# A change to a kernel

A Trainium2 kernel in raw Bass. Each change is traced through the code before it is run; then its result is given, and at the end why.

## The inputs

From the reference program:

~~~python
kernel_name = 'mk_conv_preact_d2_conv_nhwc128_f325e6'
~~~

The reference program's inputs, by name, type and shape:

~~~text
x: float32 [8, 32, 128, 128]
L0_conv_weight_real: float32 [32, 32, 128, 65]
L0_conv_weight_imag: float32 [32, 32, 128, 65]
L1_conv_norm1_w: float32 [1]
L1_conv_norm1_b: float32 [1]
L1_conv_Kcw: float32 [1, 32, 32, 17, 2]
L1_conv_Ksw: float32 [32, 1]
L1_conv_Qcw: float32 [1, 32, 32, 17, 2]
L1_conv_Qsw: float32 [32, 1]
L1_conv_Vcw: float32 [1, 32, 32, 17, 2]
L1_conv_Vsw: float32 [32, 1]
L1_conv_Pcw: float32 [32, 1, 64, 33, 2]
L1_conv_Psw: float32 [1, 32]
L1_conv_attn_w: float32 [1]
L1_conv_attn_b: float32 [1]
L1_conv_norm2_w: float32 [1]
L1_conv_norm2_b: float32 [1]
L1_conv_m0cw: float32 [1, 1, 64, 33, 2]
L1_conv_m0sw: float32 [1, 1]
L1_conv_m1cw: float32 [1, 1, 64, 33, 2]
L1_conv_m1sw: float32 [1, 1]
L1_conv_mon_w: float32 [1]
L1_conv_mon_b: float32 [1]
~~~

## The kernel

This version passes the check below. Parts that the changes do not touch are left out, as marked.

~~~python
from contextlib import ExitStack
import numpy as np
import concourse.bass as bass
from concourse import mybir
F32 = mybir.dt.float32
ALU = mybir.AluOpType
ACT = mybir.ActivationFunctionType
AX = mybir.AxisListType
B, T, N = 8, 32, 128
NH = 32
P = 128
NIMG = B * T
# ... lines 13 to 16 left out
JT = 9
CH = B
# ... lines 19 to 21 left out
PIX = N * N
EPS = 1e-5
# ... lines 24 to 27 left out
ROW_HF = np.array([QUARTERS[g][k] for g in range(4) for c in range(2) for k in range(KQ)])
# ... lines 29 to 38 left out
def shape_constants():
# ... lines 40 to 70 left out
    cov0 = np.where(ROW_HF == 0, 0.0, 1.0)[:, None] * np.ones((1, P))
    energy0 = cov0 * np.where(ROW_HF == -32, 0.5, 1.0)[:, None]
# ... lines 73 to 94 left out
        ("twos", np.full((P, P), 2.0)), ("mask", np.tile(np.eye(KQ), (P // KQ, 1))),
# ... lines 96 to 152 left out
def done(s, steps, by=1):
    return by * steps + begins(s)
def build(nc, x, w_all, consts, cat, weights, wat, out):
# ... lines 156 to 175 left out
    def free_all(eng):
        for s in pending:
            eng.sem_inc(s, START[s.name])
# ... lines 179 to 192 left out
    with whole:
        def keep(name, cols):
            return whole.enter_context(nc.sbuf_tensor(name, [P, cols], F32))
        cst = keep("cst", consts.shape[1])
        def K(name, lo=0, hi=P):
            a, n = cat[name]
            return cst[lo:hi, a:a + n]
        ps = [whole.enter_context(nc.psum_tensor(f"bank{i}", [P, 512], F32)) for i in range(8)]
        small = keep("small", wat["q_r"][0])
        coef, g_r, g_i = keep("coef", 2 * MF * NH), keep("g_r", NH * JT), keep("g_i", NH * JT)
# ... lines 203 to 206 left out
        def SM(name):
            return W(name, small, 0)
        gn_scale = keep("gn_scale", B)
        gn_shift = keep("gn_shift", B)
        early = ExitStack()
        qk = early.enter_context(nc.sbuf_tensor("qk", [P, vp_base - qk_base], F32))
        def linker(eng, link):
            count = [0]
            def run(ins):
                count[0] += 1
                ins.then_inc(link, 1)
                eng.wait_ge(link, count[0])
# ... lines 219 to 224 stand in the diff
            link(nc.vector.tensor_tensor(tmp, tmp, v, ALU.mult))
            link(nc.vector.tensor_scalar(tmp, tmp, -0.5, 1.5, ALU.mult, ALU.add))
            link(nc.vector.tensor_tensor(r, r, tmp, ALU.mult))
        with ExitStack() as st:
            def sb(name, cols):
                return st.enter_context(nc.sbuf_tensor(name, [P, cols], F32))
# ... lines 231 to 239 left out
            cols, grp, tmp = sb("s0_cols", 16), sb("s0_grp", 16), sb("s0_tmp", 8)
            const_in, col_ps, tot_ps, tot_sb = sem("const_in"), sem("s0_col_ps"), sem("s0_tot_ps"), sem("s0_tot_sb")
            x_in, summed = sem("s0_x_in", 8), sem("s0_summed", 8, 1)
            squared = sem("s0_squared", 8)
            lk, lk_w, col_sb, grp_ps, var_ready, root_ready = (
                sem("s0_" + n) for n in ("link", "link_w", "col_sb", "grp_ps", "var_ready", "root_ready"))
            with nc.Block() as block:
# ... lines 247 to 261 left out
                def _(act):
# ... lines 263 to 267 left out
                    act.wait_ge(var_ready, 1)
                    nc.scalar.activation(gn_scale[:, :], grp[:, 8:16], ACT.Sqrt).then_inc(root_ready, 1)
                @block.vector
                def _(dve):
                    tt, ts, stt = nc.vector.tensor_tensor, nc.vector.tensor_scalar, nc.vector.scalar_tensor_tensor
                    link_w = linker(dve, lk_w)
                    v3 = lambda t: t.rearrange("p (f n) -> p f n", n=NH)
                    bc = lambda name: SM(name).unsqueeze(1).broadcast_to([P, MF, NH])
# ... lines 276 to 279 left out
                    for c, op in (("r", ALU.add), ("i", ALU.subtract)):
                        z = VP("v_" + c)[:, 0:NH]
                        link_w(tt(z, z, VP("vrev_" + c), op))
                        link_w(ts(z, z, 0.5, None, ALU.mult))
# ... lines 284 to 289 left out
                    link_w(ts(c4[:, :, 0], h_r, K("is_re"), None, ALU.mult))
# ... lines 291 to 294 left out
                    dve.wait_ge(tot_ps, 1)
                    link = linker(dve, lk)
                    dve.wait_ge(tot_ps, 1)
# ... lines 298 to 304 left out
                    mean, var = grp[:, 0:8], grp[:, 8:16]
# ... lines 306 to 311 left out
                def _(pe):
# ... lines 313 to 316 left out
                            last = nc.tensor.matmul(ps[0][32 * q:32 * q + 32, :], K("ones")[:, 0:32], t[:, 512 * (q % 2):512 * (q % 2) + 512],
                                                    start=start, stop=stop, tile_position=(0, 32 * q))
# ... lines 319 to 327 left out
                    pe.wait_ge(summed[7], done(summed, T // 8))
                    pe.sem_inc(tot_ps, 1)
# ... lines 330 to 333 left out
                            last = nc.tensor.matmul(ps[2 + q][:, k:k + 1], tot[rows, k * N:(k + 1) * N], K("ident")[rows, 32 * q:32 * q + 1],
                                                    start=True, stop=True, tile_position=(32 * q, 0))
# ... lines 336 to 339 left out
        with ExitStack() as st:
            def sb(name, cols):
                return st.enter_context(nc.sbuf_tensor(name, [P, cols], F32))
# ... lines 343 to 363 left out
            with nc.Block() as block:
                @block.sync
                def _(sp):
# ... lines 367 to 379 left out
                    for n in range(4):
                        sp.wait_ge(stored[n], done(stored, T // 4, 128))
                @block.gpsimd
                def _(pool):
                    free_all(pool)
                    with pool.Fori(0, T // 4) as i:
                        for n in range(4):
# ... lines 387 to 389 left out
                            pool.sem_inc(edge_begun, 1)
# ... lines 391 to 429 left out
                def _(act):
# ... lines 431 to 436 left out
                    def odd(i, u):
                        act.wait_ge(*prev2(edge, i, u, 4))
                        for h in range(2):
# ... lines 440 to 442 left out
                            nc.scalar.copy(turned[u][:, h, 1], ps[6 + h][:, 0:ND]).then_inc(odd_sb[h][u], 1)
# ... lines 444 to 490 left out
        with ExitStack() as st:
            def sb(name, cols):
                return st.enter_context(nc.sbuf_tensor(name, [P, cols], F32))
# ... lines 494 to 513 left out
            sym_r, sym_i, tmp = (sb("s2_" + n, NH * JT) for n in ("sym_r", "sym_i", "tmp"))
            def QK(name):
                return W(name, qk, qk_base)
            with nc.Block() as block:
                @block.sync
                def _(sp):
# ... lines 520 to 534 left out
                    with sp.Fori(1, STEPS // 2) as i:
                        for u in range(2):
                            for done in (made_act, made_dve):
                                sp.wait_ge(done[GROUPS - 1], 2 * i + u - 1)
# ... lines 539 to 541 left out
                def _(pool):
                    free_all(pool)
                    nc.gpsimd.memset(mov[:, :], 0.0).then_inc(cleared, 1)
                    with pool.Fori(0, STEPS // 2) as i:
                        for u in range(2):
# ... lines 547 to 552 left out
                            pool.sem_inc(res_free[u], 1)
# ... lines 554 to 567 left out
                def make(eng, copy, scale, f, done, i, u, g):
# ... lines 569 to 575 left out
                    scale(mv[p0 + 32:p0 + 64, :, f, 1, :, js], rv[u][p0:p0 + 32, :, :, js], -1.0).then_inc(done[g], 1)
                def group(g):
                    return ps[g][:, 0:32 * GJ].rearrange("p (j f a b) -> p f a b j", f=2, a=2, b=B)
                def copy_plus(i, u, g):
# ... lines 580 to 582 left out
                    nc.scalar.copy(plus[g][:, :].rearrange("p (a b j) -> p a b j", a=2, b=B), group(g)[:, 0]).then_inc(plus_sb[g], 1)
# ... lines 584 to 626 left out
                def _(dve):
                    link = linker(dve, lk)
                    tt, ts = nc.vector.tensor_tensor, nc.vector.tensor_scalar
# ... lines 630 to 656 left out
        with ExitStack() as st:
            def sb(name, cols):
                return st.enter_context(nc.sbuf_tensor(name, [P, cols], F32))
# ... lines 660 to 666 left out
            grp, tmp = sb("s3_grp", 512), sb("s3_tmp", 256)
# ... lines 668 to 670 left out
            zeroed, tot_ps, lk, var_ready, root_ready = (sem("s3_" + n) for n in ("zeroed", "tot_ps", "link", "var_ready", "root_ready"))
            with nc.Block() as block:
# ... lines 673 to 692 left out
                def _(pe):
# ... lines 694 to 716 left out
                    for h in range(2):
                        pe.wait_ge(added[h][0], done(added[h], T // 2))
                        pe.wait_ge(added[h][1], done(added[h], T // 2))
                    pe.wait_ge(summed, done(summed, T))
                    pe.wait_ge(sqsummed, done(sqsummed, T))
                    for k in range(2):
                        nc.tensor.matmul(ps[4 + k][:, :], K("ones"), acc[:, k * 512:(k + 1) * 512], start=True, stop=True)
                        last = nc.tensor.matmul(ps[6 + k][:, :], K("ones"), acq[:, k * 512:(k + 1) * 512], start=True, stop=True)
                    last.then_inc(tot_ps, 1)
                @block.scalar
                def _(act):
                    def halves(i, u):
                        for h in range(2):
                            act.wait_ge(*now(col_ps[h], i, u))
                            act.wait_ge(*prev2(row_ps[h], i, u))
                            nc.scalar.copy(half[u][h][:, :], ps[2 * u + h][:, :]).then_inc(col_sb[h][u], 1)
# ... lines 733 to 745 left out
                    for u in range(2):
                        act.wait_ge(stored[u], done(stored, T // 2, 16))
                    act.wait_ge(var_ready, 1)
                    nc.scalar.activation(gn2_scale[:, :], grp[:, 256:512], ACT.Sqrt).then_inc(root_ready, 1)
                @block.vector
                def _(dve):
# ... lines 752 to 770 left out
                    dve.wait_ge(tot_ps, 1)
# ... lines 772 to 776 left out
                    mean, var = grp[:, 0:256], grp[:, 256:512]
# ... lines 778 to 787 left out
        img_sum, img_sumsq = keep("img_sum", NIMG), keep("img_sumsq", NIMG)
# ... lines 789 to 795 left out
        def images(tile, i, u, lo=0, hi=B):
# ... lines 797 to 814 left out
        def copy_rows(eng, copy, scale, i, u, h, rf, row_ps, row_sb, col_ps):
# ... lines 816 to 822 left out
            copy(turned[:, :, :, 1, :], v[:, :, :, 0, :]).then_inc(row_sb[h], 1)
        with ExitStack() as st:
            def sb(name, cols):
                return st.enter_context(nc.sbuf_tensor(name, [P, cols], F32))
# ... lines 827 to 921 left out
        with ExitStack() as st:
            def sb(name, cols):
                return st.enter_context(nc.sbuf_tensor(name, [P, cols], F32))
            mean, ex2, r, r_tmp = (sb("s5_" + n, 2) for n in ("mean", "ex2", "r", "r_tmp"))
# ... lines 926 to 934 left out
            stat_ps, var_ready, root_ready, lk, lkp, padded, r_spread, r_ps = (
# ... lines 936 to 951 left out
            with nc.Block() as block:
# ... lines 953 to 957 left out
                def _(pe):
# ... lines 959 to 966 left out
                    nc.tensor.matmul(ps[0][:, 0:NIMG], K("ones"), r_diag[:, :], start=True, stop=True).then_inc(r_ps, 1)
# ... lines 968 to 1002 left out
                def _(act):
                    nc.scalar.copy(LU3[0:64, :, :], U3[0:64, 0:17:2, :]).then_inc(packed, 1)
                    act.wait_ge(var_ready, 1)
                    nc.scalar.activation(r[:, :], ex2[:, :], ACT.Sqrt).then_inc(root_ready, 1)
                    nc.scalar.copy(LU3[64:128, 0:8, :], U3[0:64, 1:17:2, :]).then_inc(packed, 1)
# ... lines 1008 to 1028 left out
                def _(pool):
# ... lines 1030 to 1037 left out
                    pool.sem_inc(padded, 1)
                @block.vector
                def _(dve):
                    link = linker(dve, lk)
                    tt, ts = nc.vector.tensor_tensor, nc.vector.tensor_scalar
                    link(nc.vector.memset(img_sum[:, :], 0.0))
                    nc.vector.tensor_scalar_mul(img_sum[0:1, :], spec_u[0:1, 0:NIMG], float(PIX)).then_inc(means_in, 1)
# ... lines 1045 to 1051 left out
                    for gb in range(2):
                        ts(r_diag[:, gb * P:(gb + 1) * P], K("ident"), r[:, gb:gb + 1], None, ALU.mult).then_inc(r_spread, 1)
                    dve.wait_ge(sym_ps, 1)
                    ts(O3[:, MF - 1, :], ps[2][:, 0:NIMG], 1.0 / 128, None, ALU.mult).then_inc(weighted, 1)
# ... lines 1056 to 1063 left out
                    dve.sem_inc(low_ready, 1)
# ... lines 1065 to 1092 left out
                    dve.wait_ge(taken, done(taken, TU))
# ... lines 1094 to 1103 left out
                    dve.sem_inc(shifted, 1)
# ... lines 1105 to 1109 left out
                    dve.sem_inc(turned_probs, 1)
# ... lines 1111 to 1128 left out
                    dve.sem_inc(mix_ready, 1)
# ... lines 1130 to 1133 left out
                        link(nc.vector.scalar_tensor_tensor(m, m, r[:, gb:gb + 1], K("ident"), ALU.mult, ALU.add))
        turned.close()
        end_stage()
        with ExitStack() as st:
            def sb(name, cols):
                return st.enter_context(nc.sbuf_tensor(name, [P, cols], F32))
# ... lines 1140 to 1148 left out
            col = [sb(f"s6_col{g}", P) for g in range(2)]
# ... lines 1150 to 1170 left out
            with nc.Block() as block:
                @block.gpsimd
                def _(pool):
# ... lines 1174 to 1188 left out
                    with pool.Fori(1, MF) as f:
                        for g in range(2):
# ... lines 1191 to 1193 left out
                            pool.sem_inc(prepared, 1)
                            prepare(f, g)
                @block.tensor
                def _(pe):
                    def apply_h(i, u, g, pair):
# ... lines 1199 to 1202 left out
                        pe.sem_inc(pair_begun, 1)
# ... lines 1204 to 1228 left out
                    def turn_back(i, u, g):
                        pe.wait_ge(*this(flat_sb[g], i, u))
                        pe.wait_ge(spec_sb[1 - g], i + g + begins(spec_sb))
                        nc.tensor.matmul(ps[7][:, g * P:(g + 1) * P], flat[g][:, :], K("ident"), start=True, stop=True).then_inc(turned_ps[g], 1)
# ... lines 1233 to 1260 left out
                def _(act):
                    def copy_flat(i, u, g):
                        act.wait_ge(*this(out_ps[g], i, u))
                        act.wait_ge(*so_far(turned_ps[g], i, u))
                        nc.scalar.copy(flat[g][:, :], ps[6][:, g * P:(g + 1) * P]).then_inc(flat_sb[g], 1)
                    def copy_spec(i, u, g):
                        act.wait_ge(*this(turned_ps[g], i, u))
                        nc.scalar.copy(spec_o[:, bass.ds((U * i + u) * NIMG + g * P, P)], ps[7][:, g * P:(g + 1) * P]).then_inc(spec_sb[g], 1)
# ... lines 1269 to 1289 left out
        conv_var = keep("conv_var", NIMG)
        conv = spec_u
        with ExitStack() as st:
            def sb(name, cols):
                return st.enter_context(nc.sbuf_tensor(name, [P, cols], F32))
# ... lines 1295 to 1300 left out
            g_in, t_ps, t_sb, y_ps, y_sb, j_ps, pr_sb, c_sb, sq_sb, e_ps = (
                sem("s8_" + n, 2, s) for n, s in (("g_in", 0), ("t_ps", 1), ("t_sb", 1), ("y_ps", 1), ("y_sb", 1), ("j_ps", 1),
# ... lines 1303 to 1307 left out
            with nc.Block() as block:
# ... lines 1309 to 1320 left out
                def _(pe):
# ... lines 1322 to 1325 left out
                            last = nc.tensor.matmul(ps[u][:, g * P:(g + 1) * P], gs[u][:, g * P:(g + 1) * P], K("ident"),
                                                    start=True, stop=True)
                        last.then_inc(t_ps[u], 1)
                    def mix(i, u):
# ... lines 1330 to 1334 left out
                        last.then_inc(y_ps[u], 1)
# ... lines 1336 to 1339 left out
                    def energy(i, u, first=False):
                        pe.wait_ge(*now(sq_sb, i, u))
                        nc.tensor.matmul(E, K("twos"), sq[u][:, :], start=first, stop=False).then_inc(e_ps[u], 1)
# ... lines 1343 to 1362 left out
                        last = nc.tensor.matmul(ps[7][0:1, NIMG + g * P:NIMG + (g + 1) * P], mix_const[:, g:g + 1], K("ident"),
                                                start=True, stop=True)
# ... lines 1365 to 1369 left out
                    nc.tensor.matmul(E, K("energy0"), sq[0][:, :], start=False, stop=True).then_inc(e0_ps, 1)
                @block.scalar
                def _(act):
                    def copy_turned(i, u):
                        act.wait_ge(*now(t_ps, i, u))
                        act.wait_ge(*prev2(y_ps, i, u))
                        nc.scalar.copy(gt[u][:, :], ps[u][:, 0:NIMG]).then_inc(t_sb[u], 1)
# ... lines 1377 to 1394 left out
                def _(dve):
# ... lines 1396 to 1398 left out
                    def total(i, u, f, attention):
                        dve.wait_ge(*now(y_ps, i, u))
# ... lines 1401 to 1403 left out
                        nc.vector.tensor_scalar(pr[u][:, :], ys[u][:, :], SM("m0_r")[:, f], None, ALU.mult).then_inc(pr_sb[u], 1)
# ... lines 1405 to 1423 left out
                    nc.vector.memset(img_sum[:, :], 0.0).then_inc(sum_sb, 1)
                    dve.wait_ge(sum_sb, 1)
                    nc.vector.tensor_tensor(img_sum[0:1, :], ps[7][0:1, NIMG:2 * NIMG], ys[0][0:1, :], ALU.add).then_inc(sum_sb, 1)
# ... lines 1427 to 1449 left out
        def copy_half(i, u, h, half, bank, inv_ps, half_sb, out_ps):
# ... lines 1451 to 1453 left out
            nc.scalar.copy(half[:, :], bank[:, :]).then_inc(half_sb[h][u], 1)
        with ExitStack() as st:
            def sb(name, cols):
                return st.enter_context(nc.sbuf_tensor(name, [P, cols], F32))
# ... lines 1458 to 1464 left out
            by_image = half[:, :].rearrange("p (y n) -> p n y", n=P)
            PAIRS = P // CH // 2
            chunk_ready, zeroed = sem("s9_chunk_ready", 2), sem("s9_zeroed")
            inv_ps, half_sb, y_ps, y_sb = ([sem(f"s9_{n}{h}_", 2, 1) for h in range(2)] for n in ("inv_ps", "half_sb", "y_ps", "y_sb"))
# ... lines 1469 to 1472 left out
            with nc.Block() as block:
                @block.sync
                def _(sp):
# ... lines 1476 to 1483 left out
                    for u in range(2):
                        sp.wait_ge(stored[u], done(stored, 2 * PAIRS, 64))
# ... lines 1486 to 1499 left out
                def _(pe):
# ... lines 1501 to 1504 left out
                    def pixels(g, i, k, u):
                        pe.wait_ge(*now(g_in, i, u, 16))
                        for h in range(2):
# ... lines 1508 to 1513 left out
                            last.then_inc(y_ps[h][u], 1)
# ... lines 1515 to 1523 left out
                def halves(eng, copy, i, k, u, h):
                    eng.wait_ge(*now(inv_ps[h], i, u))
                    copy(by_image[:, bass.ds(8 * k + 4 * h, 4), :], ps[2 * u + h][:, :].rearrange("p (n y) -> p n y", n=4)).then_inc(half_sb[h][u], 1)
                @block.scalar
                def _(act):
                    def out_pixels(g, i, k, u, more):
                        act.wait_ge(*now(y_ps[0], i, u))
                        act.wait_ge(*prev2(stored, i, u, 64))
                        nc.scalar.activation(y[u][:, 0:512], ps[4 + 2 * u][:, :], ACT.Identity, bias=mix_const[:, g:g + 1]).then_inc(y_sb[0][u], 1)
                        if more:
                            act.wait_ge(*now(y_ps[1], i, u))
# ... lines 1535 to 1539 left out
                    for g in range(2):
# ... lines 1541 to 1544 left out
                        with act.Fori(0, PAIRS) as i:
                            for u in range(2):
                                halves(act, nc.scalar.copy, i + PAIRS * g, 2 * i + u, u, 0)
# ... lines 1548 to 1553 left out
                def _(dve):
                    for g in range(2):
                        if g:
                            for u in range(2):
                                dve.wait_ge(y_ps[1][u], PAIRS + 1)
                                dve.sem_inc(group_done, 1)
# ... lines 1560 to 1562 left out
                        with dve.Fori(0, PAIRS) as i:
                            for u in range(2):
                                n = i + PAIRS * g
                                dve.wait_ge(*now(y_ps[1], n, u))
# ... lines 1567 to 1569 left out
                                nc.vector.tensor_reduce(sums[:, bass.ds(2 * i + u + 16 * g, 1)], sq, AX.X, ALU.add).then_inc(reduced, 1)
                    dve.wait_ge(reduced, done(reduced, 4 * PAIRS))
                    nc.vector.tensor_reduce(total[:, :], sums[:, :].rearrange("p (g k) -> p g k", g=2), AX.X, ALU.add).then_inc(reduced, 1)
                    dve.wait_ge(reduced, done(reduced, 4 * PAIRS + 1))
# ... lines 1574 to 1582 stand in the diff
        conv1_3 = conv1[:, :].rearrange("p (n f) -> p n f", f=MF)
        def conv1_of(i, u, lo=0, hi=B):
            return conv1[:, :].rearrange("p (b t f) -> p t b f", b=B, t=T)[:, bass.ds(2 * i + u, 1), lo:hi, :].rearrange("p o b f -> p (o b) f")
# ... lines 1586 to 1592 left out
        with ExitStack() as st:
            def sb(name, cols):
                return st.enter_context(nc.sbuf_tensor("s10_" + name, [P, cols], F32))
            def lsem(n, k=None, starts=0):
                return sem("s10_" + n, k, starts)
# ... lines 1598 to 1606 left out
            y_in, chunk_scaled, chunk_ready = lsem("y_in", 2), lsem("chunk_scaled", 2), lsem("chunk_ready", 2)
            inv_ps, half_sb, out_ps, taken, v_ready = ([lsem(f"{n}{h}_", 2, s) for h in range(2)] for n, s in (
                ("inv_ps", 1), ("half_sb", 0), ("out_ps", 1), ("taken", 1), ("v_ready", 0)))
            row_ps, col_ps = ([lsem(f"{n}{h}_", 2, s) for h in range(2)] for n, s in (("row_ps", 0), ("col_ps", 1)))
            spec_done = lsem("spec_done", 2, 1)
            multiplied, energy_ready = lsem("multiplied", 2), lsem("energy_ready", 2)
            conv_ready, summed = lsem("conv_ready", 2), lsem("summed", 2, 1)
            crossed, y_scaled, scales_ready = lsem("crossed", 2), lsem("y_scaled", 2, 1), lsem("scales_ready")
            chunk_begun, scale_begun, conv_begun, energy_begun = (lsem(n) for n in ("chunk_begun", "scale_begun", "conv_begun", "energy_begun"))
            row_sb = lsem("row_sb", 2, 1)
# ... lines 1617 to 1622 stand in the diff
                def _(sp):
                    with sp.Fori(0, NT) as i:
                        for u in range(2):
                            sp.wait_ge(*prev2(taken[1], i, u))
                            sp.dma_start(yin[u][:, :], laid_channel(y_d, 2 * i + u)).then_inc(y_in[u], 16)
                @block.gpsimd
                def _(pool):
                    free_all(pool)
# ... lines 1631 to 1637 stand in the diff
                        nc.gpsimd.tensor_tensor(ch3[u][:, 0:MF, :].rearrange("p f n -> p n f"), images(conv[:, :], i, u),
                                                per_image(conv_scale[:, :], i, u).unsqueeze(2).broadcast_to([P, CH, MF]), ALU.mult
                                                ).then_inc(chunk_scaled[u], 1)
                        pool.wait_ge(*now(chunk_scaled, i, u))
                        nc.gpsimd.tensor_copy(ch3[u][0:1, 0, :], per_image(const[0:1, :], i, u)).then_inc(chunk_ready[u], 1)
                    def scale_y(i, u):
                        pool.wait_ge(*now(y_in, i, u, 16))
                        pool.sem_inc(scale_begun, 1)
                        by_image = yin[u][:, :].rearrange("y (n w) -> y n w", n=CH)
                        nc.gpsimd.tensor_tensor(by_image, by_image, per_image(y_scale[:, :], i, u).unsqueeze(2).broadcast_to([P, CH, N]),
                                                ALU.mult).then_inc(y_scaled[u], 1)
                    def filtered(i, u):
# ... lines 1650 to 1652 left out
                        pool.sem_inc(conv_begun, 1)
# ... lines 1654 to 1656 left out
                        pool.sem_inc(energy_begun, 1)
# ... lines 1658 to 1664 left out
                            filtered(i, u)
                            scale_y(i + 1, u)
                    for u in range(2):
# ... lines 1668 to 1675 stand in the diff
                                         prev(taken[h], i, u), inv_ps)
                    def inv_cols(i, u):
                        for h in range(2):
# ... lines 1679 to 1699 left out
                    turn(NT - 1, True)
                @block.scalar
                def _(act):
# ... lines 1703 to 1708 stand in the diff
                    def gelu(i, u):
                        for h in range(2):
                            act.wait_ge(*now(taken[h], i, u))
                            w = slice(512 * h, 512 * h + 512)
# ... lines 1713 to 1716 left out
                    def turn(i, last):
                        for u in range(2):
# ... lines 1719 to 1721 left out
                            copy_rows(act, nc.scalar.copy, nc.scalar.mul, i, u, 1, rf[u], row_ps, row_sb, col_ps)
# ... lines 1723 to 1731 left out
                    for u in range(2):
                        act.wait_ge(m_stored[u], done(m_stored, NT, 16))
                @block.vector
                def _(dve):
# ... lines 1736 to 1764 stand in the diff
                        for h in range(2):
                            dve.wait_ge(*now(out_ps[h], i, u))
                            w = slice(512 * h, 512 * h + 512)
                            tt(v[u][:, w], ps[6 + h][:, :], yin[u][:, w], ALU.add).then_inc(taken[h][u], 1)
                    def spectrum(i, u):
                        for h in range(2):
                            dve.wait_ge(*now(col_ps[h], i, u))
                            four = slice(4 * h * MF, (4 * h + 4) * MF)
# ... lines 1773 to 1777 left out
                            ts(per_image(img_sum[0:1, :], i, u, 4 * h, 4 * h + 4), x[0:1, 0, :, 0], float(PIX), None, ALU.mult)
                        last.then_inc(multiplied[u], 1)
                    def correlate(i, u):
                        pd = prod[u][:, :].rearrange("p (a n f) -> p a n f", a=2, f=MF)
                        dve.wait_ge(*now(conv_ready, i, u))
                        for h in range(2):
                            x = ps[4 + h][:, 0:8 * MF].rearrange("r (n a f) -> r a n f", n=4, a=2)
                            tt(pd[:, 1, 4 * h:4 * h + 4], conv1_of(i, u, 4 * h, 4 * h + 4), x[:, 0], ALU.mult).then_inc(crossed[u], 1)
                            dve.sem_inc(spec_done[h], 1)
                    def sums(i, u):
                        dve.wait_ge(*now(squared, i, u))
                        nc.vector.tensor_reduce(per_image(img_sumsq[:, :], i, u), sq[:, :].rearrange("y (n w) -> y n w", n=CH), AX.X,
                                                ALU.add).then_inc(reduced, 1)
                    def spectrum_sums(i, u):
# ... lines 1792 to 1794 left out
                        nc.vector.tensor_reduce(images(esum[:, :], i, u).rearrange("p n a -> p a n"), pd[:, :, :, 1:MF], AX.X, ALU.add)
                        nc.vector.tensor_copy(per_image(cross0[:, :], i, u), pd[:, 1, :, 0]).then_inc(summed[u], 1)
# ... lines 1797 to 1806 left out
                    link(nc.vector.memset(img_sum[:, :], 0.0))
# ... lines 1808 to 1812 left out
        with ExitStack() as st:
            def sb(name, cols):
                return st.enter_context(nc.sbuf_tensor("s11_" + name, [P, cols], F32))
            def lsem(n, k=None, starts=0):
                return sem("s11_" + n, k, starts)
            names = ("x", "m", "y")
            tin = {n: [sb(f"{n}{k}", CW) for k in range(4)] for n in names}
            res = [sb(f"res{u}", CW) for u in range(2)]
            half = [[sb(f"half{u}{h}", 512) for h in range(2)] for u in range(2)]
# ... lines 1822 to 1828 stand in the diff
            chunk_scaled, chunk_ready = lsem("chunk_scaled", 2), lsem("chunk_ready", 2)
            inv_ps, half_sb, out_ps, taken = ([lsem(f"{n}{h}_", 2, 1) for h in range(2)] for n in ("inv_ps", "half_sb", "out_ps", "taken"))
            herm_ps, herm_sb, tot_ps, var_ready, root_ready, lk, zeroed, const_ready = (
                lsem(n) for n in ("herm_ps", "herm_sb", "tot_ps", "var_ready", "root_ready", "link", "zeroed", "const_ready"))
            chunk_begun = lsem("chunk_begun")
            src = {"m": m_d, "y": y_d, "x": x1_d}
            with nc.Block() as block:
# ... lines 1836 to 1846 left out
                @block.gpsimd
                def _(pool):
                    free_all(pool)
# ... lines 1850 to 1856 stand in the diff
                        nc.gpsimd.tensor_tensor(ch3[u][:, :, 0:MF], conv1_of(i, u),
                                                per_image(conv_scale[:, :], i, u).unsqueeze(2).broadcast_to([P, CH, MF]), ALU.mult
                                                ).then_inc(chunk_scaled[u], 1)
                        pool.wait_ge(*now(chunk_scaled, i, u))
                        nc.gpsimd.tensor_copy(ch3[u][0:1, :, 0], per_image(const[0:1, :], i, u)).then_inc(chunk_ready[u], 1)
                    prepare(0, 0)
                    prepare(0, 1)
                    with pool.Fori(1, NT) as i:
                        for u in range(2):
                            prepare(i, u)
# ... lines 1867 to 1879 stand in the diff
                                         prev2(half_sb[h], i, u), inv_ps)
                    def turn(i, last):
                        for u in range(2):
# ... lines 1883 to 1891 left out
                def _(act):
                    act.wait_ge(herm_ps, 1)
                    nc.scalar.activation(herm_sq[:, :], ps[2][:, 0:NIMG], ACT.Square).then_inc(herm_sb, 1)
# ... lines 1895 to 1900 stand in the diff
                    def scale_y(i, n):
                        act.wait_ge(t_in["y"][n], 16 * (i + 1))
                        for b in range(CH):
                            w = slice(b * N, (b + 1) * N)
                            last = nc.scalar.activation(tin["y"][n][:, w], tin["y"][n][:, w], ACT.Copy,
                                                        scale=a_scale[:, bass.ds(4 * i + n + T * b, 1)])
# ... lines 1907 to 1920 left out
                    for u in range(2):
                        act.wait_ge(stored[u], done(stored, NT, 16))
                @block.vector
                def _(dve):
# ... lines 1925 to 1953 stand in the diff
                            dve.wait_ge(*now(y_scaled, i2, u))
                            dve.wait_ge(*prev2(stored, i2, u, 16))
                            for h in range(2):
                                dve.wait_ge(*now(out_ps[h], i2, u))
                                w = slice(512 * h, 512 * h + 512)
                                tt(res[u][:, w], ps[4 + 2 * u + h][:, :], tin["y"][n][:, w], ALU.add).then_inc(y_added[h][u], 1)
                                dve.sem_inc(taken[h][u], 1)
# ... lines 1961 to 1963 left out
                            for b in range(CH):
                                w = slice(b * N, (b + 1) * N)
                                last = stt(res[u][:, w], tin["m"][n][:, w], m_scale[:, bass.ds(4 * i + n + T * b, 1)], res[u][:, w],
# ... lines 1967 to 1987 left out
~~~

## The check

Each version is built for the chip and then run in the instruction-level simulator with its race detector on. The run must end, and the outputs must be finite and agree with the reference within bounds. A version can fail by a data race, a semaphore race, a deadlock, NaN or inf, wrong values, a read of memory that it has not written, or a refusal by the build. The simulator fills memory that was never written with NaN and refuses most reads of bytes that still belong to an earlier tile. The race detector takes semaphore waits and drains, with what follows from them, as order. Queue order serves between TensorE's matmuls and transposes, except in the row-tile case below; on another engine it does not order a compute instruction's write after an earlier compute instruction's read, whatever the distance. It also counts as data races, when nothing orders them, two engines on one PSUM bank and 32-partition quadrant, reads included; two matmuls from different row tiles of one tiling mode into one bank and quadrant; and two Pool instructions in which different Q7 cores both read or both write the same 16 partitions, the cores being counted from each operand's start partition. A wait on an engine's compute instruction covers its earlier compute instructions. Most reads of SBUF or PSUM bytes last written under another tensor's name are refused, padding included.

## Change 1, to the kernel above

~~~diff
--- before.py
+++ after.py
@@ -219,6 +219,8 @@
             return run
         def inv_std(dve, link, v, r, tmp, var_ready, root_ready, n):
             nc.vector.tensor_scalar(v, v, 0.0, EPS, ALU.max, ALU.add).then_inc(var_ready, 1)
+            refined_root(dve, link, v, r, tmp, root_ready, n)
+        def refined_root(dve, link, v, r, tmp, root_ready, n):
             dve.wait_ge(root_ready, n)
             link(nc.vector.reciprocal(r, r))
             link(nc.vector.tensor_tensor(tmp, r, r, ALU.mult))
@@ -1574,9 +1576,21 @@
                     for g in range(2):
                         nc.vector.tensor_scalar(img_sumsq[:, g * P:(g + 1) * P], K("ident"), total[:, g:g + 1], None, ALU.mult)
         end_stage()
-        alpha, a_scale, a_shift, conv_scale, const, y_scale = (
-            keep(n, NIMG) for n in ("alpha", "a_scale", "a_shift", "conv_scale", "const", "y_scale"))
-        mean, var, root, tmp, tmp2 = (keep("img_" + n, NIMG) for n in ("mean", "var", "root", "tmp", "tmp2"))
+        a_scale, conv_scale, const, y_scale = (keep(n, NIMG) for n in ("a_scale", "conv_scale", "const", "y_scale"))
+        alpha, a_col, a_shift, c_col, const_col, y_col, mean, var, root, tmp, tmp2, conv_tot = (keep("img_" + n, 2) for n in (
+            "alpha", "a_col", "a_shift", "c_col", "const_col", "y_col", "mean", "var", "root", "tmp", "tmp2", "conv_tot"))
+        spread = [keep(f"spread{k}", NIMG) for k in range(3)]
+        def on_diagonal(k, col, done):
+            for g in range(2):
+                nc.vector.tensor_scalar(spread[k][:, g * P:(g + 1) * P], K("ident"), col[:, g:g + 1], None, ALU.mult).then_inc(done, 1)
+        def by_image(out, tile, ones, start=True, stop=True):
+            for g in range(2):
+                last = nc.tensor.matmul(out[:, g:g + 1], tile[:, g * P:(g + 1) * P], ones, start=start, stop=stop)
+            return last
+        def as_row(out, col):
+            for g in range(2):
+                last = nc.tensor.matmul(out[0:1, g * P:(g + 1) * P], col[:, g:g + 1], K("ident"), start=True, stop=True)
+            return last
         esum = keep("esum", 2 * NIMG)
         cross0 = keep("cross0", NIMG)
         conv1 = spec_o
@@ -1617,6 +1631,8 @@
             squared, reduced, zeroed = lsem("squared"), lsem("reduced", None, 1), lsem("zeroed")
             m_stored = lsem("m_stored", 2, 16)
             tot_ps, var_ready, root_ready, lk = (lsem(n) for n in ("tot_ps", "var_ready", "root_ready", "link"))
+            a_spread, y_spread, conv_spread, row_known = (lsem(n) for n in ("a_spread", "y_spread", "conv_spread", "row_known"))
+            a_ps, y_ps, const_ps, conv_ps = (lsem(n) for n in ("a_ps", "y_ps", "const_ps", "conv_ps"))
             MR, MI = SM("m1_r"), SM("m1_i")
             with nc.Block() as block:
                 @block.sync
@@ -1631,7 +1647,7 @@
                     for t in chunk:
                         nc.gpsimd.memset(t[:, :], 0.0).then_inc(zeroed, 1)
                     pool.wait_ge(zeroed, 2)
-                    pool.wait_ge(scales_ready, 1)
+                    pool.wait_ge(scales_ready, 3)
                     def prepare(i, u):
                         pool.wait_ge(*prev2(inv_ps[1], i, u))
                         pool.sem_inc(chunk_begun, 1)
@@ -1668,8 +1684,17 @@
                         filtered(NT - 1, u)
                 @block.tensor
                 def _(pe):
-                    nc.tensor.matmul(ps[0][:, 0:NIMG], K("ones"), img_sum[:, :], start=True, stop=True)
-                    nc.tensor.matmul(ps[0][:, NIMG:2 * NIMG], K("ones"), img_sumsq[:, :], start=True, stop=True).then_inc(tot_ps, 1)
+                    by_image(ps[0][:, 0:2], img_sum, K("ones")[:, 0:1])
+                    by_image(ps[0][:, 2:4], img_sumsq, K("ones")[:, 0:1])
+                    by_image(ps[0][:, 4:6], conv_var, K("ident")[:, 0:1]).then_inc(tot_ps, 1)
+                    pe.wait_ge(a_spread, 2)
+                    nc.tensor.matmul(ps[1][:, 0:NIMG], K("ones"), spread[0][:, :], start=True, stop=True).then_inc(a_ps, 1)
+                    pe.wait_ge(y_spread, 2)
+                    nc.tensor.matmul(ps[2][:, 0:NIMG], K("ones"), spread[1][:, :], start=True, stop=True).then_inc(y_ps, 1)
+                    pe.wait_ge(row_known, 1)
+                    as_row(ps[3], const_col).then_inc(const_ps, 1)
+                    pe.wait_ge(conv_spread, 2)
+                    nc.tensor.matmul(ps[5][:, 0:NIMG], K("ones"), spread[2][:, :], start=True, stop=True).then_inc(conv_ps, 1)
                     def inv_rows(i, u):
                         for h in range(2):
                             inverse_rows(pe, i, u, h, lambda n: ch3[u][:, :, n], now(chunk_ready, i, u), ps[6 + h],
@@ -1703,6 +1728,12 @@
                     for n, t in enumerate((var, tmp2, tmp2)):
                         act.wait_ge(var_ready, n + 1)
                         nc.scalar.activation(root[:, :], t[:, :], ACT.Sqrt).then_inc(root_ready, 1)
+                    act.wait_ge(y_ps, 1)
+                    nc.scalar.copy(y_scale[:, :], ps[2][:, 0:NIMG]).then_inc(scales_ready, 1)
+                    act.wait_ge(const_ps, 1)
+                    nc.scalar.copy(const[0:1, :], ps[3][0:1, 0:NIMG]).then_inc(scales_ready, 1)
+                    act.wait_ge(a_ps, 1)
+                    nc.scalar.copy(a_scale[:, :], ps[1][:, 0:NIMG])
                     def halves(i, u):
                         for h in range(2):
                             copy_half(i, u, h, half[u][h], ps[6 + h], inv_ps, half_sb, out_ps)
@@ -1736,29 +1767,35 @@
                     tt, ts, stt = nc.vector.tensor_tensor, nc.vector.tensor_scalar, nc.vector.scalar_tensor_tensor
                     link = linker(dve, lk)
                     dve.wait_ge(tot_ps, 1)
-                    link(ts(mean[:, :], ps[0][:, 0:NIMG], 1.0 / PIX, None, ALU.mult))
-                    link(ts(var[:, :], ps[0][:, NIMG:2 * NIMG], 1.0 / PIX, None, ALU.mult))
+                    link(ts(mean[:, :], ps[0][:, 0:2], 1.0 / PIX, None, ALU.mult))
+                    link(ts(var[:, :], ps[0][:, 2:4], 1.0 / PIX, None, ALU.mult))
+                    link(nc.vector.tensor_copy(conv_tot[:, :], ps[0][:, 4:6]))
                     link(tt(tmp[:, :], mean[:, :], mean[:, :], ALU.mult))
                     link(tt(var[:, :], var[:, :], tmp[:, :], ALU.subtract))
                     inv_std(dve, link, var[:, :], root[:, :], tmp[:, :], var_ready, root_ready, 1)
-                    link(ts(a_scale[:, :], root[:, :], SM("attn_w"), None, ALU.mult))
-                    link(tt(a_shift[:, :], mean[:, :], a_scale[:, :], ALU.mult))
+                    link(ts(a_col[:, :], root[:, :], SM("attn_w"), None, ALU.mult))
+                    on_diagonal(0, a_col, a_spread)
+                    link(tt(a_shift[:, :], mean[:, :], a_col[:, :], ALU.mult))
                     link(ts(a_shift[:, :], a_shift[:, :], -1.0, SM("attn_b"), ALU.mult, ALU.add))
                     link(ts(var[:, :], var[:, :], -EPS, None, ALU.add))
-                    link(tt(tmp2[:, :], a_scale[:, :], a_scale[:, :], ALU.mult))
+                    link(tt(tmp2[:, :], a_col[:, :], a_col[:, :], ALU.mult))
                     link(tt(tmp2[:, :], tmp2[:, :], var[:, :], ALU.mult))
                     inv_std(dve, link, tmp2[:, :], root[:, :], tmp[:, :], var_ready, root_ready, 2)
-                    link(tt(alpha[:, :], a_scale[:, :], root[:, :], ALU.mult))
+                    link(tt(alpha[:, :], a_col[:, :], root[:, :], ALU.mult))
                     link(ts(alpha[:, :], alpha[:, :], SM("norm2_w"), None, ALU.mult))
-                    link(tt(const[:, :], mean[:, :], alpha[:, :], ALU.mult))
-                    link(ts(const[:, :], const[:, :], -1.0, SM("norm2_b"), ALU.mult, ALU.add))
-                    link(ts(const[:, :], const[:, :], SM("m0sw"), None, ALU.mult))
-                    link(ts(y_scale[:, :], alpha[:, :], SM("m0sw"), None, ALU.mult))
+                    link(ts(y_col[:, :], alpha[:, :], SM("m0sw"), None, ALU.mult))
                     link(tt(tmp2[:, :], alpha[:, :], alpha[:, :], ALU.mult))
-                    link(tt(tmp2[:, :], tmp2[:, :], conv_var[:, :], ALU.mult))
-                    inv_std(dve, link, tmp2[:, :], root[:, :], tmp[:, :], var_ready, root_ready, 3)
-                    link(tt(conv_scale[:, :], alpha[:, :], root[:, :], ALU.mult))
-                    dve.sem_inc(scales_ready, 1)
+                    link(tt(tmp2[:, :], tmp2[:, :], conv_tot[:, :], ALU.mult))
+                    nc.vector.tensor_scalar(tmp2[:, :], tmp2[:, :], 0.0, EPS, ALU.max, ALU.add).then_inc(var_ready, 1)
+                    on_diagonal(1, y_col, y_spread)
+                    link(tt(const_col[:, :], mean[:, :], alpha[:, :], ALU.mult))
+                    link(ts(const_col[:, :], const_col[:, :], -1.0, SM("norm2_b"), ALU.mult, ALU.add))
+                    ts(const_col[:, :], const_col[:, :], SM("m0sw"), None, ALU.mult).then_inc(row_known, 1)
+                    refined_root(dve, link, tmp2[:, :], root[:, :], tmp[:, :], root_ready, 3)
+                    link(tt(c_col[:, :], alpha[:, :], root[:, :], ALU.mult))
+                    on_diagonal(2, c_col, conv_spread)
+                    dve.wait_ge(conv_ps, 1)
+                    nc.vector.tensor_copy(conv_scale[:, :], ps[5][:, 0:NIMG]).then_inc(scales_ready, 1)
                     def layer_input(i, u):
                         dve.wait_ge(*now(y_scaled, i, u))
                         dve.wait_ge(*prev2(m_stored, i, u, 16))
@@ -1822,7 +1859,10 @@
             chunk = [sb(f"chunk{u}", 64 * CH) for u in range(2)]
             ch3 = [c[:, :].rearrange("p (n f) -> p n f", f=64) for c in chunk]
             herm_sq = sb("herm_sq", NIMG)
-            m_scale, energy, cov = (sb(n, NIMG) for n in ("m_scale", "energy", "cov"))
+            m_scale = sb("m_scale", NIMG)
+            energy, cov, m_col = (sb(n, 2) for n in ("energy", "cov", "m_col"))
+            m_spread, conv_spread, row_known, m_ps, conv_ps, const_ps = (
+                lsem(n) for n in ("m_spread", "conv_spread", "row_known", "m_ps", "conv_ps", "const_ps"))
             t_in = {n: lsem(f"{n}_in", 4) for n in names}
             stored, finished = lsem("stored", 2, 16), lsem("finished", 2, 1)
             y_scaled, y_added, m_added = lsem("y_scaled", 2), [lsem(f"y_added{h}_", 2) for h in range(2)], lsem("m_added", 2)
@@ -1850,7 +1890,7 @@
                     for t in chunk:
                         nc.gpsimd.memset(t[:, :], 0.0).then_inc(zeroed, 1)
                     pool.wait_ge(zeroed, 2)
-                    pool.wait_ge(const_ready, 1)
+                    pool.wait_ge(const_ready, 3)
                     def prepare(i, u):
                         pool.wait_ge(*prev2(inv_ps[1], i, u))
                         pool.sem_inc(chunk_begun, 1)
@@ -1867,13 +1907,23 @@
                 @block.tensor
                 def _(pe):
                     nc.tensor.matmul(ps[2][:, 0:NIMG], K("herm"), conv1_3[:, :, 0], start=True, stop=True).then_inc(herm_ps, 1)
-                    nc.tensor.matmul(ps[0][:, 0:NIMG], K("ones"), img_sum[:, :], start=True, stop=True)
-                    nc.tensor.matmul(ps[0][:, NIMG:2 * NIMG], K("ones"), img_sumsq[:, :], start=True, stop=True)
-                    nc.tensor.matmul(ps[3][:, 0:NIMG], K("twos"), esum[:, NIMG:2 * NIMG], start=True, stop=False)
-                    nc.tensor.matmul(ps[3][:, 0:NIMG], K("cov0"), cross0[:, :], start=False, stop=True)
-                    nc.tensor.matmul(ps[1][:, 0:NIMG], K("twos"), esum[:, 0:NIMG], start=True, stop=False)
+                    by_image(ps[0][:, 0:2], img_sum, K("ones")[:, 0:1])
+                    by_image(ps[0][:, 2:4], img_sumsq, K("ones")[:, 0:1])
+                    def two_sums(out, first, first_row, second, second_row):
+                        for g in range(2):
+                            images = slice(g * P, (g + 1) * P)
+                            nc.tensor.matmul(out[:, g:g + 1], first[:, images], first_row, start=True, stop=False)
+                            last = nc.tensor.matmul(out[:, g:g + 1], second[:, images], second_row, start=False, stop=True)
+                        return last
+                    two_sums(ps[3], esum[:, NIMG:2 * NIMG], K("twos")[:, 0:1], cross0, K("cov0")[:, 0:1])
                     pe.wait_ge(herm_sb, 1)
-                    nc.tensor.matmul(ps[1][:, 0:NIMG], K("energy0"), herm_sq[:, :], start=False, stop=True).then_inc(tot_ps, 1)
+                    two_sums(ps[1], esum[:, 0:NIMG], K("twos")[:, 0:1], herm_sq, K("energy0")[:, 0:1]).then_inc(tot_ps, 1)
+                    pe.wait_ge(m_spread, 2)
+                    nc.tensor.matmul(ps[4][:, 0:NIMG], K("ones"), spread[0][:, :], start=True, stop=True).then_inc(m_ps, 1)
+                    pe.wait_ge(conv_spread, 2)
+                    nc.tensor.matmul(ps[6][:, 0:NIMG], K("ones"), spread[1][:, :], start=True, stop=True).then_inc(conv_ps, 1)
+                    pe.wait_ge(row_known, 1)
+                    as_row(ps[5], const_col).then_inc(const_ps, 1)
                     def rows(i, u):
                         for h in range(2):
                             inverse_rows(pe, i, u, h, lambda n: ch3[u][:, n, :], now(chunk_ready, i, u), ps[2 * u + h],
@@ -1895,6 +1945,10 @@
                     for n in range(2):
                         act.wait_ge(var_ready, n + 1)
                         nc.scalar.activation(root[:, :], var[:, :], ACT.Sqrt).then_inc(root_ready, 1)
+                    act.wait_ge(m_ps, 1)
+                    nc.scalar.copy(m_scale[:, :], ps[4][:, 0:NIMG]).then_inc(const_ready, 1)
+                    act.wait_ge(const_ps, 1)
+                    nc.scalar.copy(const[0:1, :], ps[5][0:1, 0:NIMG]).then_inc(const_ready, 1)
                     def halves(i, u):
                         for h in range(2):
                             copy_half(i, u, h, half[u][h], ps[2 * u + h], inv_ps, half_sb, out_ps)
@@ -1925,29 +1979,33 @@
                     tt, ts, stt = nc.vector.tensor_tensor, nc.vector.tensor_scalar, nc.vector.scalar_tensor_tensor
                     link = linker(dve, lk)
                     dve.wait_ge(tot_ps, 1)
-                    link(nc.vector.tensor_copy(energy[:, :], ps[1][:, 0:NIMG]))
-                    link(nc.vector.tensor_copy(cov[:, :], ps[3][:, 0:NIMG]))
+                    link(nc.vector.tensor_copy(energy[:, :], ps[1][:, 0:2]))
+                    link(nc.vector.tensor_copy(cov[:, :], ps[3][:, 0:2]))
                     link(nc.vector.tensor_copy(var[:, :], energy[:, :]))
                     inv_std(dve, link, var[:, :], root[:, :], tmp[:, :], var_ready, root_ready, 1)
-                    link(nc.vector.tensor_copy(conv_scale[:, :], root[:, :]))
-                    link(ts(mean[:, :], ps[0][:, 0:NIMG], 1.0 / PIX, None, ALU.mult))
-                    link(ts(var[:, :], ps[0][:, NIMG:2 * NIMG], 1.0 / PIX, None, ALU.mult))
+                    link(nc.vector.tensor_copy(c_col[:, :], root[:, :]))
+                    link(ts(mean[:, :], ps[0][:, 0:2], 1.0 / PIX, None, ALU.mult))
+                    link(ts(var[:, :], ps[0][:, 2:4], 1.0 / PIX, None, ALU.mult))
                     link(tt(tmp[:, :], mean[:, :], mean[:, :], ALU.mult))
                     link(tt(var[:, :], var[:, :], tmp[:, :], ALU.subtract))
-                    link(tt(cov[:, :], cov[:, :], conv_scale[:, :], ALU.mult))
+                    link(tt(cov[:, :], cov[:, :], c_col[:, :], ALU.mult))
                     link(ts(cov[:, :], cov[:, :], 2.0, None, ALU.mult))
                     link(stt(var[:, :], var[:, :], SM("m1sw"), cov[:, :], ALU.mult, ALU.add))
-                    link(tt(energy[:, :], energy[:, :], conv_scale[:, :], ALU.mult))
-                    link(tt(energy[:, :], energy[:, :], conv_scale[:, :], ALU.mult))
+                    link(tt(energy[:, :], energy[:, :], c_col[:, :], ALU.mult))
+                    link(tt(energy[:, :], energy[:, :], c_col[:, :], ALU.mult))
                     link(stt(var[:, :], var[:, :], SM("m1sw"), energy[:, :], ALU.mult, ALU.add))
                     inv_std(dve, link, var[:, :], root[:, :], tmp[:, :], var_ready, root_ready, 2)
                     link(ts(root[:, :], root[:, :], SM("mon_w"), None, ALU.mult))
-                    link(tt(conv_scale[:, :], conv_scale[:, :], root[:, :], ALU.mult))
-                    link(ts(m_scale[:, :], root[:, :], SM("m1sw"), None, ALU.mult))
-                    link(tt(tmp[:, :], mean[:, :], m_scale[:, :], ALU.mult))
+                    link(ts(m_col[:, :], root[:, :], SM("m1sw"), None, ALU.mult))
+                    on_diagonal(0, m_col, m_spread)
+                    link(tt(c_col[:, :], c_col[:, :], root[:, :], ALU.mult))
+                    on_diagonal(1, c_col, conv_spread)
+                    link(tt(tmp[:, :], mean[:, :], m_col[:, :], ALU.mult))
                     link(tt(tmp[:, :], a_shift[:, :], tmp[:, :], ALU.subtract))
-                    link(ts(const[:, :], tmp[:, :], SM("mon_b"), None, ALU.add))
-                    dve.sem_inc(const_ready, 1)
+                    ts(const_col[:, :], tmp[:, :], SM("mon_b"), None, ALU.add).then_inc(row_known, 1)
+                    dve.wait_ge(conv_ps, 1)
+                    nc.vector.tensor_copy(conv_scale[:, :], ps[6][:, 0:NIMG]).then_inc(const_ready, 1)
+                    dve.wait_ge(const_ready, 3)
                     with dve.Fori(0, T // 4) as i:
                         for n in range(4):
                             u, i2 = n % 2, 2 * i + n // 2
~~~

### Trace

1. Hunks in order.
 - `inv_std` is split: the first instruction stays, the rest becomes `refined_root`.
 - Keeps: seven 256-column tiles leave (`alpha`, `a_shift`, `mean`, `var`, `root`, `tmp`, `tmp2`). Twelve 2-column tiles and three 256-column `spread` tiles enter, with helpers `on_diagonal`, `by_image`, `as_row`.
 - Stage 10: eight semaphores; Pool waits `scales_ready` 3; PE uses `ps[0]` columns 0 to 5 and `ps[1]`, `ps[2]`, `ps[3]`, `ps[5]`; ACT copies `y_scale`, `const[0:1]`, `a_scale`; DVE works on columns and copies `conv_scale`.
 - Stage 11: six semaphores; Pool waits `const_ready` 3; PE adds `two_sums` and banks 4, 5, 6; ACT copies `m_scale` and `const`; DVE works on columns, copies `conv_scale` and waits `const_ready` 3.

2. Space and names. Per partition, 7 × 1024 bytes leave and 3 × 1024 + 12 × 8 enter; stage 11 also shrinks. `by_image` was an access pattern in stage 9. Is it clobbered for that stage's `halves`? Stage 9's block closes before the `def` runs, and `scale_y` assigns its own local `by_image`. `images = slice(...)` in `two_sums` is likewise local. Names are no fault.

3. Arithmetic of `by_image`. A matmul gives `lhsT.T @ rhs`. With lhsT `img_sum[:, 0:128]` and rhs `K("ones")[:, 0:1]`, out[m, 0] is the column sum for image m; g=1 gives images 128 to 255. `conv_var` against `K("ident")[:, 0:1]` picks row 0. The old code used `conv_var` elementwise on all partitions beside replicated values, so row 0 is a valid copy and every row is written. Image 200 lands at partition 72, column 1.

4. `on_diagonal` then `K("ones")`: `spread[k][p, g*128+n] = ident[p,n]*col[p,g]`, and the column sum returns col[n, g] on every partition. `as_row`: lhsT `[128,1]`, rhs identity, out `[1,128]` at partition 0, which equals col[n, g]. Readers use only `const[0:1, ...]`, the row that ACT writes. Shapes agree: 256 fp32 columns fit one 512-column bank.

5. Several `start=True` matmuls go into `ps[0]`. Does a later start spoil an earlier column? The Trainium skill's PSUM page says a first matmul clears the written bits of the bank, not data. Each group here is one matmul, so nothing is lost. In `two_sums`, g=0 starts column 0 and adds to it before g=1 starts column 1, so no two groups are open at once. `cov0` and `energy0` have equal columns (`* np.ones((1, P))`, and `energy0` is `cov0` times a `[:, None]` factor), and `twos` is constant, so one column carries the same weights.

6. Stage 10 handshake. DVE order: `tot_ps` 1, `a_spread` to 2, `var_ready` 1 is met before that, then `var_ready` 2, `var_ready` 3, `y_spread` to 2, `row_known` 1, `root_ready` 3, `conv_spread` to 2, `conv_ps` 1. PE waits in the order a, y, row, conv. ACT does three square roots, then waits `y_ps`, `const_ps`, `a_ps`. Each wait needs only earlier steps, so no cycle. `scales_ready` gets exactly 1+1 from ACT and 1 from DVE; wait 3 needs all of them, so no other set of increments can meet it.

7. DVE same-engine hazards. The third `tmp2` write is not linked, yet `refined_root` reads `v`. It carries `then_inc(var_ready, 1)`, ACT waits that, and DVE waits `root_ready` 3, so the write is covered. `root` is rewritten by ACT only after `var_ready` 3, which follows the linked `alpha` that read it. `const_col`: two linked steps, then an in-place one with `row_known`. `y_col`, `a_col` and `c_col` are linked before `on_diagonal` reads them, and within stage 10 no later line rewrites them. Ordered.

8. `img_sum` is cleared later in stage 10 by `link(nc.vector.memset(img_sum[:, :], 0.0))`, after PE read it. DVE has waited `tot_ps`, put on the last of those matmuls; PE finishes in program order. Closed.

9. The riskiest access: `nc.scalar.copy(a_scale[:, :], ps[1][:, 0:NIMG])` carries no increment and comes after ACT's two `scales_ready` increments. Can PE write bank 1 in its loop first? The first loop writes are `ps[6 + h]`. `copy_half` on ACT reads those banks and increments `half_sb`, and it stands after the `a_scale` copy in ACT's program. The inverse output also goes to `ps[6 + h]`, read by `layer_input`; `gelu` waits `taken` on ACT before the forward transform. The forward banks' lines are partly left out, but their input comes through ACT, and a wait on ACT covers its earlier copy. Banks 2, 3 and 5 have readers that precede `scales_ready` 3, which gates Pool's `prepare` and so `chunk_ready`. The tile `a_scale` itself is read by ACT's `scale_y` in stage 11, past the block end, in the printed lines.

10. Stage 11. PE waits m, conv, row; DVE signals m, conv, row and only then waits `conv_ps`; ACT waits `m_ps`, `const_ps` after its square roots. No cycle. Bank 4 is read by ACT, 5 by ACT, 6 by DVE, each counted in `const_ready`. Pool's wait at 3 gates `chunk_ready`, so `rows` into `ps[0..3]` and outputs into `ps[4..7]` come later. DVE reads of banks 0, 1 and 3 precede `conv_ps`. DVE reads `m_scale` in the loop after its own wait at 3. `spread[0]`, `spread[1]` and `c_col` are rewritten after the stage 10 block.

11. Engines and operands. GpSimd touches no PSUM; ACT and DVE write fp32 SBUF from PSUM; `ident` times a `[P,1]` pointer is the form used for `r_diag`. `SM(...)` now meets image partitions instead of replicas. `attn_w`, `norm2_w` and `m0sw` had to be equal on all rows already for `y_scale`; `norm2_b`, `attn_b` and `mon_b` reached only row 0, and their fill lines are left out. As entries read as per-partition scalars alongside the others, nothing printed makes them differ.

12. Weighing: no fault follows from the printed lines. The riskiest access is the uncounted ACT read of `ps[1]`, closed by ACT's later `half_sb` increment in `copy_half`. What remains is the hidden fill of the bias columns and unseen uses of the narrowed tiles. The forecast is a pass.

Verdict before the run: it passes the check (chance of passing: 87 in 100).

### Result

The version passed the check. It also gave the right result on a Trainium2 chip.

## Why change 1 passed

A near version failed with a data race:

~~~text
PsumBankConflict: PSUM bank conflict (core 0): Activation READ(bank3) and the earlier PE WRITE(bank3) both use PSUM bank 3, partitions 0-31, and nothing orders them: the earlier instruction is PE instruction #17660 and engine Activation is only synchronized with PE instructions through #17659.
Prior Instruction I-7538 :  PE Matmult wait:S[s10_conv_spread]>=2 out=[dt.float32@bank3_set:[[512, 128], [1, 256]]] in=[dt.float32@spread2_set:[[256, 128], [1, 256]], dt.float32@cst_set+1426:[[2480, 128], [1, 128]]] start_tensor_calc=True stop_tensor_calc=True tile_size=(128, 128) tile_position=(0, 0)  update:S[s10_conv_ps]++1
[cut]
~~~

From that version to this one:

~~~diff
--- before.py
+++ after.py
@@ -1691,9 +1691,9 @@
                     nc.tensor.matmul(ps[1][:, 0:NIMG], K("ones"), spread[0][:, :], start=True, stop=True).then_inc(a_ps, 1)
                     pe.wait_ge(y_spread, 2)
-                    nc.tensor.matmul(ps[1][:, NIMG:2 * NIMG], K("ones"), spread[1][:, :], start=True, stop=True).then_inc(y_ps, 1)
+                    nc.tensor.matmul(ps[2][:, 0:NIMG], K("ones"), spread[1][:, :], start=True, stop=True).then_inc(y_ps, 1)
                     pe.wait_ge(row_known, 1)
-                    as_row(ps[3][:, NIMG:2 * NIMG], const_col).then_inc(const_ps, 1)
+                    as_row(ps[3], const_col).then_inc(const_ps, 1)
                     pe.wait_ge(conv_spread, 2)
-                    nc.tensor.matmul(ps[3][:, 0:NIMG], K("ones"), spread[2][:, :], start=True, stop=True).then_inc(conv_ps, 1)
+                    nc.tensor.matmul(ps[5][:, 0:NIMG], K("ones"), spread[2][:, :], start=True, stop=True).then_inc(conv_ps, 1)
                     def inv_rows(i, u):
                         for h in range(2):
@@ -1730,7 +1730,7 @@
                         nc.scalar.activation(root[:, :], t[:, :], ACT.Sqrt).then_inc(root_ready, 1)
                     act.wait_ge(y_ps, 1)
-                    nc.scalar.copy(y_scale[:, :], ps[1][:, NIMG:2 * NIMG]).then_inc(scales_ready, 1)
+                    nc.scalar.copy(y_scale[:, :], ps[2][:, 0:NIMG]).then_inc(scales_ready, 1)
                     act.wait_ge(const_ps, 1)
-                    nc.scalar.copy(const[0:1, :], ps[3][0:1, NIMG:2 * NIMG]).then_inc(scales_ready, 1)
+                    nc.scalar.copy(const[0:1, :], ps[3][0:1, 0:NIMG]).then_inc(scales_ready, 1)
                     act.wait_ge(a_ps, 1)
                     nc.scalar.copy(a_scale[:, :], ps[1][:, 0:NIMG])
@@ -1796,5 +1796,5 @@
                     on_diagonal(2, c_col, conv_spread)
                     dve.wait_ge(conv_ps, 1)
-                    nc.vector.tensor_copy(conv_scale[:, :], ps[3][:, 0:NIMG]).then_inc(scales_ready, 1)
+                    nc.vector.tensor_copy(conv_scale[:, :], ps[5][:, 0:NIMG]).then_inc(scales_ready, 1)
                     def layer_input(i, u):
                         dve.wait_ge(*now(y_scaled, i, u))
@@ -1922,5 +1922,5 @@
                     nc.tensor.matmul(ps[4][:, 0:NIMG], K("ones"), spread[0][:, :], start=True, stop=True).then_inc(m_ps, 1)
                     pe.wait_ge(conv_spread, 2)
-                    nc.tensor.matmul(ps[4][:, NIMG:2 * NIMG], K("ones"), spread[1][:, :], start=True, stop=True).then_inc(conv_ps, 1)
+                    nc.tensor.matmul(ps[6][:, 0:NIMG], K("ones"), spread[1][:, :], start=True, stop=True).then_inc(conv_ps, 1)
                     pe.wait_ge(row_known, 1)
                     as_row(ps[5], const_col).then_inc(const_ps, 1)
@@ -2005,5 +2005,5 @@
                     ts(const_col[:, :], tmp[:, :], SM("mon_b"), None, ALU.add).then_inc(row_known, 1)
                     dve.wait_ge(conv_ps, 1)
-                    nc.vector.tensor_copy(conv_scale[:, :], ps[4][:, NIMG:2 * NIMG]).then_inc(const_ready, 1)
+                    nc.vector.tensor_copy(conv_scale[:, :], ps[6][:, 0:NIMG]).then_inc(const_ready, 1)
                     dve.wait_ge(const_ready, 3)
                     with dve.Fori(0, T // 4) as i:
~~~

The rule is in the check: two engines on one PSUM bank and 32-partition quadrant, reads included, must be ordered, whatever the columns. The Trainium skill's PSUM page states the same hazard for the chip, by bank and quadrant.

The risky place is the setup chain in stage 10. ACT waits `const_ps`, then reads the const row, while PE goes on to the conv matmul, which waits only for `conv_spread` from DVE. Nothing makes that matmul wait for ACT's copy. Here they are apart: `as_row(ps[3], const_col)` uses bank 3, and the conv matmul writes `ps[5][:, 0:NIMG]`.

The near version put the row at `ps[3][:, NIMG:2 * NIMG]` and the conv result at `ps[3][:, 0:NIMG]`. The message names an ACT read of bank 3 against PE #17660, the matmul waiting `s10_conv_spread`, with ACT synchronized only through #17659. Disjoint columns did not help.

Stage 11 had the same exposure, not run: ACT reads `m_scale` from bank 4 while the conv matmul could write columns 256 to 511 of it. Now the conv result goes to `ps[6]`. The old sharing of bank 1 needed no cure: ACT waits `y_ps`, which covers the earlier a matmul too.

The trace in hindsight. Step 9 came nearest: it tested ACT's uncounted read of bank 1 against later writes, and closed banks 2, 3 and 5 through `scales_ready` 3. That gate protects against the loop only. No step asked whether one setup matmul writes a bank that another engine is still reading for an earlier setup result; step 10 lists banks 4, 5 and 6 with their readers without drawing that point. Steps 9 and 11 rested partly on left-out lines: the forward banks and the bias columns' fill. The pass settles the bias values for the check's inputs, and the chip run gave the right result too.

To carry over. When a change adds several one-shot matmuls read out by different engines, check each bank pair by pair: a PE write waiting on one engine's semaphore is ordered by that wait after another engine's read of that bank only if that semaphore's increment itself follows the read; disjoint columns do not help.
